# A change to a kernel

A Trainium2 kernel in raw Bass. Each change is traced through the code before it is run; then its result is given, and at the end why.

## The inputs

From the reference program:

~~~python
kernel_name = 'mk_prb_d2_jaxref_r8_e3fe69'
~~~

The reference program's inputs, by name, type and shape:

~~~text
L0_attn_x: float32 [8, 512, 128]
L0_attn_Wqkv: float32 [384, 128]
L0_attn_bqkv: float32 [384]
L0_attn_gq: float32 [128]
L0_attn_gk: float32 [128]
L0_attn_Wout: float32 [128, 128]
L0_attn_bout: float32 [128]
L0_attn_gout: float32 [128]
L0_ffn_weight: float32 [128, 128]
L0_ffn_bias: float32 [128]
L1_attn_key: float32 [256, 2, 128]
L1_attn_value: float32 [256, 2, 128]
L1_attn_mag_q: float32 []
L1_attn_dir_q: float32 [128, 128]
L1_attn_A_q: float32 [8, 128]
L1_attn_B_q: float32 [128, 8]
L1_attn_bias_q: float32 [128]
L1_attn_mag_v: float32 []
L1_attn_dir_v: float32 [128, 128]
L1_attn_A_v: float32 [8, 128]
L1_attn_B_v: float32 [128, 8]
L1_attn_bias_v: float32 [128]
L1_attn_k_w: float32 [128, 128]
L1_attn_k_b: float32 [128]
L1_attn_out_w: float32 [128, 128]
L1_attn_out_b: float32 [128]
L1_ffn_w_gate: float32 [16, 128]
L1_ffn_w1_e: float32 [16, 64, 128]
L1_ffn_w3_e: float32 [16, 64, 128]
L1_ffn_w2_e: float32 [16, 128, 64]
L1_ffn_w1_s: float32 [128, 128]
L1_ffn_w3_s: float32 [128, 128]
L1_ffn_w2_s: float32 [128, 128]
~~~

## The kernel

This version passes the check below. Parts that the changes do not touch are left out, as marked.

~~~python
from contextlib import ExitStack
import numpy as np
import concourse.bass as bass
from concourse import mybir
ALU = mybir.AluOpType
ACT = mybir.ActivationFunctionType
AX_X = mybir.AxisListType.X
F32 = mybir.dt.float32
F32R = mybir.dt.float32r
I32 = mybir.dt.int32
P = 128
NB, L, D = 8, 512, 128
NJ = L // P
NT = NB * NJ
H, HD = 16, 8
MXB = 32
NBLK = D // MXB
FP6_MAX = 7.5
FP6_MAGIC = 1.5 * 2.0 ** 20
NE, EF = 16, 64
NG, EG = 4, NE // 4
TOPG, TOPK = 2, 4
NH = NT // 2
NPAIR = 6
NS = NE * EF // P + 1
FW = NS * P
QKV = 3 * D
QKVG = QKV + NE
RANK = 8
LN_EPS = 1e-5
RMS_EPS = 1.1920929e-07
DEN_EPS = 1e-6
ROUTE_EPS = 1e-6
SCALE = HD ** -0.5
NSLOT = 2 * NJ
TH = NB // 2
NBIAS = QKV + 2 * D + QKVG
NROOT = 5 * NJ
NPART = (NS - 1) // 2
EXP_BITS = 0x7F800000
MARK = -2.0
NONE = -3.0
def build(nc, d, out):
    with ExitStack() as ctx:
        def sb(name, shape, dt=F32):
            return ctx.enter_context(nc.sbuf_tensor(name, shape, dt))
        early = ctx.enter_context(ExitStack())
        def sba(name, shape, dt=F32):
            return early.enter_context(nc.sbuf_tensor(name, shape, dt))
        def bank(name):
            return ctx.enter_context(nc.psum_tensor(name, [P, 512], F32))
        def sem(name):
            return ctx.enter_context(nc.semaphore(name))
        def bc(ap, axis, n):
            ap = ap.unsqueeze(axis)
            shape = list(ap.shape)
            shape[axis] = n
            return ap.to_broadcast(shape)
        def f32(ap):
            return ap.bitcast(F32)
        def after(eng, s, n):
            if isinstance(n, int) and n <= 0:
                return
            eng.wait_ge(s, n)
        x = sb("x", [P, NB, NJ, D])
        ident = sb("ident", [P, P])
        qkv2 = sb("qkv2", [P, NB, NJ, QKVG])
        xT_hi = sb("xT_hi", [P, NB, NJ, P], F32R)
        xT_lo = sb("xT_lo", [P, NB, NJ, P], F32R)
        w1_hi = sb("w1_hi", [P, FW], F32R)
        w1_lo = sb("w1_lo", [P, FW], F32R)
        w3_hi = sb("w3_hi", [P, FW], F32R)
        w3_lo = sb("w3_lo", [P, FW], F32R)
        w2 = sb("w2", [P, NS, D])
        wout2 = sb("wout2", [P, D])
        bout2 = sb("bout2", [P, 1])
        rope_c = sba("rope_c", [P, NJ, 2, D])
        rope_s = sba("rope_s", [P, NJ, 2, D])
        wqkv = sba("wqkv", [P, QKV])
        rope_a = sba("rope_a", [P, NJ, 2 * D])
        rope_b = sba("rope_b", [P, NJ, 2 * D])
        xn = sba("xn", [P, 2, NJ, D])
        xnT = sba("xnT", [P, NJ, P])
        mxy = sba("mxy", [P, NJ, D])
        mxm = sba("mxm", [P, NJ, D])
# ... lines 86 to 134 left out
        VN = ctx.enter_context(nc.psum_tensor("VN", [P, 1024], F32))
        ND1, Q2 = (bank(n) for n in ("ND1", "Q2"))
        VK, ND0 = VN[:, 0:512], VN[:, 512:1024]
        NUM_AT, NUM_STEP = 148, 184
        NUM = VN[:, NUM_AT:NUM_AT + NJ * NUM_STEP].rearrange("p (j f) -> p j f", f=NUM_STEP)[:, :, 0:D + H]
        QB = (Q0, Q1)
        table = nc.dram_tensor("comb_table", (NE, 2, NJ, TH, P), F32).ap()
        def tiles(b):
            return b[:, :].rearrange("p (j f) -> p j f", j=NJ)
        ld_x = [sem(f"ld_x{n}") for n in range(3)]
# ... lines 145 to 157 left out
        ld_w2 = sem("ld_w2")
# ... lines 159 to 187 left out
        LNV, RSQ = 2, 5
# ... lines 189 to 234 left out
        wsum = sb("wsum", [P, 2, NH])
        comb = sb("comb", [P, NT, NE])
        combT = sb("combT", [P, 2, 2, P])
        cw = sb("cw", [P, NPART, 2, TH * P])
        prod_qk = sb("prod_qk", [P, 2, NB, D])
        prod_pv = sb("prod_pv", [P, 2, D, NB])
        psum_p = sb("psum_p", [P, 2, TH, H])
        att = sb("att", [P, TH, D])
        attT = sb("attT", [P, TH, P])
        yT = sb("yT", [P, 2, TH, P])
        fin = sb("fin", [P, 2, TH, D])
        sg = sb("sg", [P, 512])
        sgc = sb("sgc", [P, 2, 512])
        hid = sb("hid", [P, 3, 512])
        scr = sb("scr", [P, 2, TH, H, NB])
        smax = sb("smax", [P, TH, H])
        prob = sb("prob", [P, TH, H, NB])
        r_sig = sem("r_sig")
        r_step = sem("r_step")
        comb_ready = sem("comb_ready")
        combT_ps = sem("combT_ps")
        combT_ready = sem("combT_ready")
        g_ps = sem("g_ps")
        u_ps = sem("u_ps")
        sg_ready = sem("sg_ready")
        sgc_ready = sem("sgc_ready")
        hid_ready = sem("hid_ready")
        y_ps = sem("y_ps")
        yT_ready = sem("yT_ready")
        qk_prod = sem("qk_prod")
        qk_red = sem("qk_red")
        s_max = sem("s_max")
        s_sub = sem("s_sub")
        p_ready = sem("p_ready")
        pv_prod = sem("pv_prod")
        pv_red = sem("pv_red")
        p_sum = sem("p_sum")
        att_ready = sem("att_ready")
        attT_ps = sem("attT_ps")
        attT_ready = sem("attT_ready")
        yback_ps = sem("yback_ps")
        fin_ready = sem("fin_ready")
        fin_free = sem("fin_free")
        stored = sem("stored")
        STEPS = NB + 4
        DEPTH = 5
        def chunk(i, k):
            c = i - k
            return c if not isinstance(i, int) or 0 <= c < NB else None
        def run(i, k, part):
            c = chunk(i, k)
            if c is not None:
                part(c)
        LAST_L1 = NB - 3
        def run_next(i, k, part):
            c = chunk(i, k)
            if c is not None and not (isinstance(c, int) and c >= LAST_L1):
                part(c)
        def run_end(i, k, part):
            c = chunk(i, k)
            if isinstance(c, int) and c >= LAST_L1:
                part(c)
        def l1_bank(c, j):
            if isinstance(c, int) and c >= LAST_L1:
                return (Q2, Q0, Q1)[(NJ * (c - LAST_L1) + j) % 3]
            return Q2
        def pipeline(eng, step, last_step=None):
            for i in range(STEPS - 1):
                step(i)
            (last_step or step)(STEPS - 1)
        def at(i, n):
            return isinstance(i, int) and i == n
        def after_first(i):
            return not isinstance(i, int) or i > 0
        def before_last(i):
            return not isinstance(i, int) or i < STEPS - 1
        def upto(c):
            return min(c, NB) if isinstance(c, int) else c
        SB = (ND0, ND1)
        NSLICE = NSLOT * NS
        BASE = (5, 14, 23, 31, 40, 48, 57, 65)
        LAST = BASE[NSLOT - 1] + 15
        COMB_AT = BASE[1] + 15
        ROUTE_AT = (7, 9, 11, 13, 15, 17, 19, 21)
        R_ROUTE = 11
        R_ABOVE = R_ROUTE + 3
        R_MASKED = R_ROUTE + 5
        sc_bank = Q2[:, 0:NH * NE].rearrange("p (t e) -> p t e", e=NE)
        def comb_bank(h):
            return (T0, Q2)[h]
        def side(n, s):
            return (n + s) % 2
        def routed_slice(s):
            return s - 1
        def place(n):
            return n % NJ, n // NJ
        def units(k):
            return [(u, k - BASE[u]) for u in range(NSLOT)]
        def blocks(t):
            return t[:, :, :].rearrange("p j (g f) -> p (j g) f", f=MXB)
        def settle(eng):
            eng.sem_inc(waited[eng.engine], 1)
        block = ctx.enter_context(nc.Block())
        @block.sync
        def _(sp):
            xv = d["x"].rearrange("b (j p) f -> p b j f", p=P)
            sp.dma_start(x[:, 0], xv[:, 0]).then_inc(ld_x[0], 16)
            for n, g in enumerate(("gq", "gk")):
                sp.dma_start(g_qk[:, n, :], d[g].partition_broadcast(P)).then_inc(ld_gain, 16)
            sp.dma_start(wqkv[:, :], d["wqkvT"]).then_inc(ld_w0, 16)
            sp.dma_start(rope_c[:, :, 0, :], d["c_cos"]).then_inc(ld_rope, 16)
# ... lines 346 to 356 left out
            sp.dma_start(wout[:, :], d["woutT"]).then_inc(ld_wout, 16)
            sp.dma_start(g_out[:, :], d["gout"].partition_broadcast(P)).then_inc(ld_wout, 16)
            sp.dma_start(x[:, 2:NB], xv[:, 2:NB]).then_inc(ld_x[2], 16)
            sp.dma_start(mag2[:, 0:1], d["mag_q"].partition_broadcast(P)).then_inc(ld_dora, 16)
            sp.dma_start(mag2[:, 1:2], d["mag_v"].partition_broadcast(P)).then_inc(ld_dora, 16)
            sp.dma_start(w_l1[:, D:2 * D], d["k_wT"]).then_inc(ld_dora, 16)
            sp.dma_start(w_l1[:, QKV:QKVG], d["w_gateT"]).then_inc(ld_dora, 16)
            sp.dma_start(wraw[:, 0:FW - P], d["w1T"]).then_inc(ld_w1, 16)
            sp.dma_start(wraw[:, FW - P:FW], d["w1sT"]).then_inc(ld_w1, 16)
            sp.dma_start(w3raw[:, 0:FW - P], d["w3T"]).then_inc(ld_w3, 16)
            sp.dma_start(w3raw[:, FW - P:FW], d["w3sT"]).then_inc(ld_w3, 16)
            sp.dma_start(w2[:, 0:NS - 1, :], d["w2T"].rearrange("(s p) h -> p s h", p=P)).then_inc(ld_w2, 16)
            sp.dma_start(w2[:, NS - 1, :], d["w2sT"]).then_inc(ld_w2, 16)
            sp.dma_start(wout2[:, :], d["wout2T"]).then_inc(ld_w2, 16)
            sp.dma_start(bout2[:, :], d["bout2"].rearrange("(p a) -> p a", a=1)).then_inc(ld_w2, 16)
            sp.sem_inc(fin_free, 2)
            ov = out.rearrange("b (j p) f -> p b j f", p=P)
            def keep_comb(half):
                sp.wait_ge(combT_ready, half + 1)
                settle(sp)
                for k in range(2):
                    for b in range(2):
                        sp.dma_start(table[:, half, :, 2 * k + b, :].rearrange("e j p -> j e p"),
                                     combT[NJ * NE * b:NJ * NE * (b + 1), half, k, :]).then_inc(comb_kept, 16)
            def spread(n, q):
                if n == NSLOT:
                    return
                after(sp, sgc_ready, (NS - 1) * (n - 1) + 2 * q + 2)
                settle(sp)
                for r in range(2):
                    j, half = place(n)
                    src = table[4 * q + r:4 * q + r + 3:2, half, j].rearrange("s b p -> s (b p)")
                    sp.dma_start(cw[64 * r:64 * r + 64, q], src.partition_broadcast(64)).then_inc(ld_cw[q], 16)
            def slot(n):
                if n == NJ - 1:
                    keep_comb(1)
                    sp.wait_ge(comb_kept, 128)
                spread(n + 1, 0)
                if n > 1:
                    store(n - 2)
                spread(n + 1, 1)
                spread(n + 1, 2)
                if n > 1:
                    stored_of(n - 2)
                spread(n + 1, 3)
            def store(n):
                sp.wait_ge(fin_ready, n + 1)
                settle(sp)
                j, half = place(n)
                sp.dma_start(ov[:, TH * half:TH * half + TH, j, :], fin[:, n % 2]).then_inc(stored, 16)
            def stored_of(n):
                sp.wait_ge(stored, 16 * n + 16)
                sp.sem_inc(fin_free, 1)
            keep_comb(0)
            sp.wait_ge(comb_kept, 64)
            for q in range(NPART):
                spread(0, q)
            for n in range(NSLOT):
                slot(n)
            for n in range(NSLOT - 2, NSLOT):
                store(n)
                stored_of(n)
        def exp_of(act):
            def run(n):
                act.wait_ge(s_sub, n + 1)
                after(act, pv_prod, TH * n)
                after(act, p_sum, 2 * n)
                act.activation(prob[:, :, :, :], scr[:, n % 2], ACT.Exp, scale=SCALE).then_inc(p_ready, 1)
            return run
        @block.scalar
        def _(act):
            act.dma_start(ident[:, :], d["c_ident"]).then_inc(ld_const, 16)
            act.dma_start(wd[:, :], d["w_ffn"]).then_inc(ld_wd, 16)
            act.dma_start(b_sel[:, :], d["c_bsel"]).then_inc(ld_const, 16)
# ... lines 431 to 433 left out
            def evac(dst, src, wait, free, signal, count=1):
                act.wait_ge(*wait)
                for f in free:
                    after(act, *f)
                act.activation(dst, src, ACT.Copy).then_inc(signal, count)
            def bias_high():
                act.wait_ge(ld_bias, 16 * 4)
                act.wait_ge(ld_const, 32)
                act.activation(b_hi.bitcast(F32R), b_raw, ACT.Copy, scale=b_sel[:, 0:1]).then_inc(b_hi_ready, 1)
            def vu_squares():
                act.wait_ge(vu_ready, 2)
                for n in range(2):
                    a = act.activation(vu_sq[:, n, :], w_l1[:, 2 * n * D:(2 * n + 1) * D], ACT.Square,
                                       accum_out=vu_ss[:, n:n + 1])
                a.then_inc(vu_sq_ready, 1)
            def vu_norm():
                act.wait_ge(vu_norm_ps, 1)
                act.activation(vu_n[:, 0, :], T1[:, 0:2], ACT.Sqrt).then_inc(vu_root, 1)
            def high_part(dst, src, *ready):
                act.wait_ge(*ready[:2])
                act.activation(dst, src, ACT.Copy).then_inc(ready[2], 1)
# ... lines 455 to 463 left out
            def normalise_tiles(dst, src, k, which):
                for j in which:
                    a = act.activation(dst[:, j, :], src[:, j, :], ACT.Identity, bias=shift[:, k, j:j + 1],
                                       scale=root[:, 4, k * NJ + j:k * NJ + j + 1])
                return a
            def xn_tiles(c):
                after(act, mx_y, c - 1)
                normalise_tiles(xn[:, c % 2], x[:, c], 0, range(NJ)).then_inc(xn_ready, 1)
            def xn2_tiles(half):
                return lambda c: normalise_tiles(xn2, x[:, c], 1, (2 * half, 2 * half + 1)).then_inc(xn2_ready, 1)
            def xnT_evac(c):
                evac(xnT[:, :, :], tiles(T0), (xnT_ps, c + 1), [], xnT_ready)
            def xdT_evac(c):
                evac(xdT[:, :, :], tiles(T1), (xdT_ps, c + 1), [(ffn_ps, c)], xdT_ready)
            def qfT_evac(c):
                act.wait_ge(qfT_ps, c + 1)
                act.activation(qfT[:, :, :], tiles(T1), ACT.Relu).then_inc(qfT_ready, 1)
            def attnT_evac(c):
                evac(attnT[:, :, :], tiles(T0), (attnT_ps, c + 1), [], attnT_ready)
            def xn2T_hi_evac(c):
                evac(xT_hi[:, c], tiles(T1), (xn2T_ps, c + 1), [], xn2T_hi)
# ... lines 485 to 495 left out
            def out_squares(c):
                act.wait_ge(out_ps, c + 1)
                for j in range(NJ):
                    a = act.activation(sq_dump[:, j, :], ND0[:, j * D:(j + 1) * D], ACT.Square,
                                       accum_out=ss[:, 2 * NJ + j:2 * NJ + j + 1])
                a.then_inc(out_sq, 1)
            def l1_tile(j):
                def part(c):
                    evac(qkv2[:, c, j, :], l1_bank(c, j)[:, 0:QKVG], (l1_ps, NJ * c + j + 1), [], l1_kept)
                return part
            def sigmoid(h):
                act.wait_ge(l1_kept, NH * (h + 1))
                b = slice(TH * h, TH * h + TH)
                src = qkv2[:, b, :, QKV:QKVG].rearrange("p b j e -> p (b j) e")
                act.activation(sc[:, NH * h:NH * h + NH, :], src, ACT.Sigmoid).then_inc(r_sig, 1)
                if h == 1:
                    act.activation(sc_bank, src, ACT.Sigmoid).then_inc(r_sig, 1)
            def norms_rooted(i):
                act.wait_ge(ln_value, LNV * (i + 1))
                act.wait_ge(rms_value, i + 1)
                act.activation(root[:, 1, :], root[:, 0, :], ACT.Sqrt).then_inc(rooted, 1)
# ... lines 517 to 561 left out
            def combT_evac(h):
                act.wait_ge(combT_ps, h + 1)
                act.activation(combT[:, h], comb_bank(h)[:, 0:2 * P].rearrange("p (k f) -> p k f", k=2), ACT.Copy)\
                    .then_inc(combT_ready, 1)
# ... lines 566 to 582 left out
            def gate(n, s):
                act.wait_ge(g_ps, NS * n + s + 1)
                if s >= 3:
                    act.wait_ge(sgc_ready, (NS - 1) * n + s - 2)
                else:
                    after(act, hid_ready, NS * n + s - 1)
                gated = SB[side(n, s)] if s > 0 else sg
                act.activation(gated[:, :], QB[side(n, s)][:, :], ACT.Silu).then_inc(sg_ready, 1)
            def attT_evac(u):
                evac(attT[:, :, :], tiles(Q2), (attT_ps, u + 1), [(yback_ps, u)], attT_ready)
            def yT_evac(n):
                if n == 0:
                    return
                act.wait_ge(y_ps, NS * n)
                after(act, yback_ps, n - 2)
                act.activation(yT[:, (n - 1) % 2], tiles(VK), ACT.Identity, bias=bout2[:, 0:1]).then_inc(yT_ready, 1)
            act.wait_ge(ld_w2, 64)
            for k in range(LAST):
                n, s = divmod(k, NS)
                if k < NSLICE:
                    gate(n, s)
                for u, p in units(k):
                    if p == 1:
                        exp_done(u)
                    if p == 8:
                        attT_evac(u)
                if k == COMB_AT:
                    combT_evac(1)
                if s == 1 and n <= NSLOT:
                    yT_evac(n)
        @block.gpsimd
        def _(pool):
            pool.memset(ones_raw[:, :], 1.0).then_inc(ones_set, 1)
            pool.memset(v_ext[:, :, D:D + H], 1.0).then_inc(ones_set, 1)
            pool.memset(f32(bias2[:, :]), 0.0).then_inc(bias_zeroed, 1)
            at = 0
            for name, w in (("bqkv", QKV), ("bout", D), ("bffn", D)):
                pool.dma_start(b_raw[:, at:at + w], d[name].partition_broadcast(2)).then_inc(ld_bias, 16)
                at += w
            pool.dma_start(b_raw[:, at:at + QKVG], d["bl1"].partition_broadcast(2)).then_inc(ld_bias, 16)
            def weight_rounded():
                wb = wd[:, :].rearrange("p (g f) -> p g f", f=MXB)
                m0, m1, m2 = (wmx[:, n * D:(n + 1) * D] for n in range(3))
                pool.wait_ge(wd_magic, 1)
                pool.tensor_tensor(m2, m0, m1, ALU.add).then_inc(wd_round, 1)
                pool.wait_ge(wd_round, 1)
                pool.tensor_tensor(m2, m2, m1, ALU.subtract).then_inc(wd_round, 1)
# ... lines 630 to 632 left out
            def mx_over_scale(c):
                pool.wait_ge(xn_ready, c + 1)
                pool.wait_ge(mx_scale, 3 * c + 3)
                pool.tensor_tensor(blocks(mxy), blocks(xn[:, c % 2]), bc(amax[:, 2, :], 2, MXB), ALU.mult)\
                    .then_inc(mx_y, 1)
            def mx_round(c):
                pool.wait_ge(mx_m, 2 * c + 2)
                pool.tensor_tensor(mxy[:, :, :], mxy[:, :, :], mxm[:, :, :], ALU.add).then_inc(mx_q, 1)
                pool.wait_ge(mx_q, 2 * c + 1)
                pool.tensor_tensor(mxy[:, :, :], mxy[:, :, :], mxm[:, :, :], ALU.subtract).then_inc(mx_q, 1)
# ... lines 643 to 646 left out
            def rope_add(c):
                after(pool, feat_ready, c)
                after(pool, qfT_ps, c)
                for h in range(2):
                    js = slice(2 * h, 2 * h + 2)
                    pool.wait_ge(qkv_rope, NJ * c + 2 * h + 2)
                    pool.tensor_tensor(rope_ab[:, js].rearrange("p j n f -> p j (n f)"), rope_a[:, js, :],
                                       rope_b[:, js, :], ALU.add).then_inc(rope_sum, 1)
            def residual(c):
                pool.wait_ge(l0_ready, c + 1)
                settle(pool)
                pool.tensor_tensor(x[:, c], x[:, c], l0_sum[:, :, :], ALU.add).then_inc(x1_ready, 1)
            def low_part(dst, src, hi, hi_ready, ready):
                pool.wait_ge(hi_ready, 1)
                pool.tensor_tensor(dst, src, f32(hi), ALU.subtract).then_inc(ready, 1)
# ... lines 662 to 673 left out
            pipeline(pool, step)
            def product_qk(n, t, j, half):
                after(pool, qk_red, TH * n + t - 1)
                settle(pool)
                pool.tensor_tensor(prod_qk[:, t % 2], bc(qkv2[:, TH * half + t, j, 0:D], 1, NB),
                                   qkv2[:, :, j, D:2 * D], ALU.mult).then_inc(qk_prod, 1)
            def products_pv(n, j):
                pool.wait_ge(p_ready, n + 1)
                for t in range(TH):
                    u = TH * n + t
                    after(pool, pv_red, u - 1)
                    settle(pool)
                    pool.tensor_tensor(
                        prod_pv[:, t % 2].rearrange("p (h e) b -> p b h e", e=HD),
                        bc(prob[:, t].rearrange("p h b -> p b h"), 3, HD),
                        qkv2[:, :, j, 2 * D:QKV].rearrange("p b (h e) -> p b h e", e=HD),
                        ALU.mult).then_inc(pv_prod, 1)
# ... lines 691 to 694 left out
            def normalise(n):
                pool.wait_ge(p_sum, 2 * n + 2)
                pool.wait_ge(pv_red, TH * n + TH)
                heads = lambda a: a[:, :, :].rearrange("p t (h e) -> p t h e", e=HD)
                pool.tensor_tensor(heads(att), heads(att), bc(psum_p[:, 1], 3, HD), ALU.mult)\
                    .then_inc(att_ready, 1)
            def less_max(n):
                pool.wait_ge(s_max, n + 1)
                pool.tensor_tensor(scr[:, n % 2], scr[:, n % 2], bc(smax[:, :, :], 3, NB), ALU.subtract)\
                    .then_inc(s_sub, 1)
            def unit(n):
                def next_qk(t):
                    if n + 1 < NSLOT:
                        product_qk(n + 1, t, *place(n + 1))
                next_qk(0)
                less_max(n)
                next_qk(1)
                products_pv(n, n % NJ)
                next_qk(2)
                next_qk(3)
                normalise(n)
            for n in range(NSLOT):
                unit(n)
        @block.tensor
        def _(pe):
            def transposes(bank_, src, n=NJ, rows=P, signal=None):
                for j in range(n):
                    t = pe.transpose(bank_[0:rows, j * P:(j + 1) * P], src(j), ident[:, :])
                t.then_inc(signal, 1)
            def mm(o, lhsT, rhs, start, stop):
                return pe.matmul(o, lhsT, rhs, start=start, stop=stop)
            pe.wait_ge(ld_const, 32)
            pe.wait_ge(ones_set, 2)
            def weights_l1():
                pe.wait_ge(wd_ready, 1)
                pe.transpose(ND1[:, 0:P], wd[:, :], ident[:, :]).then_inc(wdT_ps, 1)
                pe.wait_ge(ld_dora, 160)
                for n in range(2):
                    t = mm(ND0[:, n * D:(n + 1) * D], A2[:, n, :], B2[:, n, :], True, True)
                t.then_inc(vu_ps, 1)
            def vu_norm():
                pe.wait_ge(vu_sq_ready, 1)
                mm(T1[:, 0:2], ones_raw[:, :], vu_ss[:, :], True, True).then_inc(vu_norm_ps, 1)
            def xd_transposes(c):
                pe.wait_ge(xd_ready, c + 1)
                if at(c, 1):
                    pe.wait_ge(vu_root, 1)
                transposes(T1, lambda j: xd[:, j, :], signal=xdT_ps)
            def xn_transposes(c):
                pe.wait_ge(xn_ready, c + 1)
                after(pe, attnT_ready, c - 1)
                transposes(T0, lambda j: xn[:, c % 2, j, :], signal=xnT_ps)
            def qf_transposes(c):
                pe.wait_ge(rope_sum, 2 * c + 2)
                pe.wait_ge(xdT_ready, c + 1)
                transposes(T1, lambda j: rope_ab[:, j, 0, :], signal=qfT_ps)
            def value_product(c):
                pe.wait_ge(qkv_act, NJ * c + NJ)
                pe.wait_ge(feat_ready, c + 1)
                for j in range(NJ):
                    t = mm(VK[:, 0:D + H], kf[:, j, :], v_ext[:, j, :], j == 0, j == NJ - 1)
                t.then_inc(vk_ps, 1)
            def xn2_transposes(i):
                def part(c):
                    pe.wait_ge(xn2_ready, 2 * c + 2)
                    pe.wait_ge(qfT_ready, upto(i - 1))
                    transposes(T1, lambda j: xn2[:, j, :], signal=xn2T_ps)
                return part
            def qkv_tile(j):
                def part(c):
# ... lines 765 to 771 left out
                    mm(q[:, 0:QKV], ones2[:, :], bias_qkv, True, False)
                    mm(q[:, 0:QKV], xnT[:, j, :], wqkv[:, :], False, True).then_inc(qkv_ps, 1)
                return part
            def numerators(c):
                pe.wait_ge(vk_ready, c + 1)
                pe.wait_ge(qfT_ready, c + 1)
                after(pe, proj_scaled, c)
                for j in range(NJ):
                    t = mm(NUM[:, j, :], qfT[:, j, :], vk_bd[:, :], True, True)
                t.then_inc(num_ps, 1)
            def attn_transposes(i):
                def part(c):
                    pe.wait_ge(attn_ready, c + 1)
                    pe.wait_ge(xnT_ready, upto(i))
                    transposes(T0, lambda j: attn[:, j, :], signal=attnT_ps)
                return part
            def output_product(c):
                pe.wait_ge(attnT_ready, c + 1)
                if c == 0:
                    pe.wait_ge(ld_wout, 32)
                mm(ND0[:, :], ones2[:, :], bc(bias_out, 1, NJ), True, False)
                for j in range(NJ):
                    t = mm(ND0[:, j * D:(j + 1) * D], attnT[:, j, :], wout[:, :], False, j == NJ - 1)
                t.then_inc(out_ps, 1)
# ... lines 796 to 804 left out
            def l1_tile(j):
                def part(c):
# ... lines 807 to 818 left out
                    mm(q[:, 0:QKVG], xT_hi[:, c, j, :], wl1_lo[:, :], False, False)
                    mm(q[:, 0:QKVG], xT_lo[:, c, j, :], wl1_hi[:, :], False, True).then_inc(l1_ps, 1)
                return part
            def comb_transposes(h):
                pe.wait_ge(comb_ready, h + 1)
                transposes(comb_bank(h), lambda k: comb[:, NH * h + 2 * NJ * k:NH * h + 2 * NJ * (k + 1), :]
                           .rearrange("p t e -> p (t e)"), n=2, signal=combT_ps)
# ... lines 826 to 853 left out
            pe.wait_ge(combT_ready, 1)
            pe.wait_ge(l1_kept, NT - 1)
            pe.wait_ge(w1_ready, 1)
            pe.wait_ge(w3_ready, 1)
            pe.wait_ge(ld_w2, 64)
            UB = (T0, T1)
            def down(n, s):
                pe.wait_ge(hid_ready, NS * n + s + 1)
                if s == 0:
                    after(pe, yT_ready, n)
                mm(VK[:, :], w2[:, routed_slice(s) % NS, :], hid[:, s % 3, :], s == 0, s == NS - 1).then_inc(y_ps, 1)
            def down_two_before(n, s):
                if s >= 2:
                    down(n, s - 2)
                elif n > 0:
                    down(n - 1, NS - 2 + s)
            def attention_transposes(n):
                pe.wait_ge(att_ready, n + 1)
                after(pe, fin_ready, n)
                transposes(Q2, lambda t: att[:, t, :], signal=attT_ps)
            def output_back(n):
                pe.wait_ge(yT_ready, n + 1)
                pe.wait_ge(attT_ready, n + 1)
                for t in range(TH):
                    pe.matmul(Q2[:, t * P:(t + 1) * P], yT[:, n % 2, t, :], ident[:, :], is_transpose=True, start=True,
                              stop=False)
                    m = mm(Q2[:, t * P:(t + 1) * P], attT[:, t, :], wout2[:, :], False, True)
                m.then_inc(yback_ps, 1)
            def gate_and_up(n, s):
                j, half = place(n)
                hi = xT_hi[:, TH * half:TH * half + TH, j, :]
                lo = xT_lo[:, TH * half:TH * half + TH, j, :]
                at = routed_slice(s) % NS
                w = slice(at * P, (at + 1) * P)
                if n == 0 and s == 1:
                    pe.wait_ge(l1_kept, NT)
                after(pe, sg_ready, NS * n + s - 1)
                g = QB[side(n, s)]
                mm(g[:, :], w1_hi[:, w], hi, True, False)
                mm(g[:, :], w1_hi[:, w], lo, False, False)
                mm(g[:, :], w1_lo[:, w], hi, False, True).then_inc(g_ps, 1)
                after(pe, hid_ready, NS * n + s - 1)
                u = UB[side(n, s)]
                mm(u[:, :], w3_hi[:, w], hi, True, False)
                mm(u[:, :], w3_hi[:, w], lo, False, False)
                mm(u[:, :], w3_lo[:, w], hi, False, True).then_inc(u_ps, 1)
            for k in range(LAST):
                n, s = divmod(k, NS)
                if k < NSLICE:
                    gate_and_up(n, s)
                if k < NSLICE + 2:
                    down_two_before(n, s)
                for u, p in units(k):
                    if p == 11:
                        output_back(u)
                    if p == 8:
                        if u == 0:
                            pe.wait_ge(r_step, R_MASKED)
                        if u == 2:
                            pe.wait_ge(combT_ready, 2)
                        attention_transposes(u)
                if k == COMB_AT:
                    pe.wait_ge(fin_ready, 2)
                    comb_transposes(1)
        @block.vector
        def _(dve):
            V = nc.vector
            def stats(k, signal):
                def part(c):
                    if k == 0 and isinstance(c, int):
                        dve.wait_ge(ld_x[min(c, 2)], 16)
                    if k == 1:
                        dve.wait_ge(x1_ready, c + 1)
                    for j in range(NJ):
                        t = V.bn_stats(bst[:, k, j, :], x[:, c, j, :])
                    t.then_inc(signal, 1)
                return part
            def ln_values(i):
# ... lines 932 to 938 left out
                V.tensor_scalar(root[:, 0, 0:2 * NJ].rearrange("p (n j) -> p n j", j=NJ), mv[:, :, :, 1], LN_EPS,
                                None, ALU.add).then_inc(ln_value, 1)
            def rms_values(i):
                run(i, 1, lambda c: dve.wait_ge(qkv_act, NJ * c + NJ))
                run(i, 2, lambda c: dve.wait_ge(out_sq, c + 1))
                V.tensor_scalar(root[:, 0, 2 * NJ:NROOT], ss[:, :], 1.0 / D, RMS_EPS, ALU.mult, ALU.add)\
                    .then_inc(rms_value, 1)
# ... lines 946 to 964 left out
                def done(ins):
                    ins.then_inc(w_step, 1)
                    k[0] += 1
                    dve.wait_ge(w_step, k[0])
# ... lines 969 to 979 left out
            def bias_rows():
                dve.wait_ge(b_hi_ready, 1)
                dve.wait_ge(ld_const, 32)
                dve.wait_ge(bias_zeroed, 1)
                V.scalar_tensor_tensor(bias2[0:2, :], b_raw, b_sel[:, 1:2], b_hi, ALU.mult, ALU.add)\
                    .then_inc(bias_ready, 1)
# ... lines 986 to 999 left out
            def vu_sum():
                dve.wait_ge(vu_ps, 1)
                dve.wait_ge(ld_dora, 160)
                for n in range(2):
                    V.tensor_tensor(w_l1[:, 2 * n * D:(2 * n + 1) * D], dir2[:, n, :], ND0[:, n * D:(n + 1) * D],
                                    ALU.add).then_inc(vu_ready, 1)
            def vu_scaled(k):
                dve.wait_ge(vu_root, 1)
                V.tensor_scalar(vu_n[:, 1, :], vu_n[:, 0, :], 1e-8, None, ALU.add).then_inc(w_step, 1)
                dve.wait_ge(w_step, k + 1)
                V.reciprocal(vu_n[:, 2, :], vu_n[:, 1, :]).then_inc(w_step, 1)
# ... lines 1011 to 1017 left out
            def low_part(dst, src, hi, hi_ready, ready):
                dve.wait_ge(hi_ready, 1)
                V.tensor_tensor(dst, src, f32(hi), ALU.subtract).then_inc(ready, 1)
# ... lines 1021 to 1029 left out
            def pairs_of(ap):
                return ap.rearrange("p (f r) -> p f r", r=2)
            def mx_maxima(c):
                dve.wait_ge(xn_ready, c + 1)
                V.tensor_reduce(amax[:, 0, :], blocks(xn[:, c % 2]), AX_X, ALU.max, apply_absolute_value=True)\
                    .then_inc(mx_scale, 1)
            def mx_scales(c):
                dve.wait_ge(mx_scale, 3 * c + 1)
                V.tensor_scalar(amax[:, 1, :], amax[:, 0, :], 1.0 / FP6_MAX, 1e-30, ALU.mult, ALU.max)\
                    .then_inc(mx_scale, 1)
                dve.wait_ge(mx_scale, 3 * c + 2)
                V.reciprocal(amax[:, 2, :], amax[:, 1, :]).then_inc(mx_scale, 1)
            def mx_magic(c):
                dve.wait_ge(mx_y, c + 1)
                V.tensor_scalar(mxm[:, :, :].bitcast(I32), mxy[:, :, :].bitcast(I32), EXP_BITS, None,
                                ALU.bitwise_and).then_inc(mx_m, 1)
                dve.wait_ge(mx_m, 2 * c + 1)
                V.tensor_scalar(mxm[:, :, :], mxm[:, :, :], 1.0, FP6_MAGIC, ALU.max, ALU.mult)\
                    .then_inc(mx_m, 1)
            def rope_tile(j):
                def part(c):
                    q = QB[j % 2]
                    dve.wait_ge(qkv_ps, NJ * c + j + 1)
                    V.tensor_tensor(rope_a[:, j, :], q[:, 0:2 * D],
                                    rope_c[:, j].rearrange("p n f -> p (n f)"), ALU.mult)
                    V.tensor_tensor(pairs_of(rope_b[:, j, :]), pairs_of(q[:, 0:2 * D])[:, :, ::-1],
                                    pairs_of(rope_s[:, j].rearrange("p n f -> p (n f)")), ALU.mult)\
                        .then_inc(qkv_rope, 1)
                return part
            def qk_norms(r):
                return root[:, r, 2 * NJ:4 * NJ].rearrange("p (j n) -> p j n", n=2)
            def features(c):
                dve.wait_ge(rope_sum, 2 * c + 2)
                V.scalar_tensor_tensor(kf[:, :, :], rope_ab[:, :, 1, :], 0.0,
                                       bc(qk_norms(4)[:, :, 1], 2, D), ALU.max, ALU.mult)\
                    .then_inc(feat_ready, 1)
            def head_blocks(c):
                dve.wait_ge(vk_ps, c + 1)
                if c == 0:
                    dve.wait_ge(ld_mask, 32)
                V.tensor_tensor(vk_bd[:, :], VK[:, 0:D + H], headmask[:, :], ALU.mult).then_inc(vk_ready, 1)
            def attention(c):
                dve.wait_ge(num_ps, c + 1)
                V.scalar_tensor_tensor(den[:, 0], bc(qk_norms(1)[:, :, 0], 2, H), DEN_EPS, NUM[:, :, D:D + H],
                                       ALU.mult, ALU.add).then_inc(den_step, 1)
                dve.wait_ge(den_step, 2 * c + 1)
                V.reciprocal(den[:, 1], den[:, 0]).then_inc(den_step, 1)
                dve.wait_ge(den_step, 2 * c + 2)
                V.tensor_tensor(attn[:, :, :].rearrange("p j (h e) -> p j h e", e=HD),
                                NUM[:, :, 0:D].rearrange("p j (h e) -> p j h e", e=HD),
                                bc(den[:, 1], 3, HD), ALU.mult).then_inc(attn_ready, 1)
            def projection_scaled(c):
                if c == 0:
                    dve.wait_ge(ld_wout, 32)
                for j in range(NJ):
                    t = V.scalar_tensor_tensor(l0_sum[:, j, :], ND0[:, j * D:(j + 1) * D],
                                               root[:, 4, 4 * NJ + j:4 * NJ + j + 1], g_out[:, :],
                                               ALU.mult, ALU.mult)
                t.then_inc(proj_scaled, 1)
            def plus_ffn(c):
                dve.wait_ge(proj_scaled, c + 1)
                dve.wait_ge(ffn_ps, c + 1)
                V.tensor_tensor(l0_sum[:, :, :], l0_sum[:, :, :], tiles(ND1), ALU.add).then_inc(l0_ready, 1)
            def xn2T_lo_part(c):
                dve.wait_ge(xn2T_hi, c + 1)
                V.tensor_tensor(xT_lo[:, c], tiles(T1), f32(xT_hi[:, c]), ALU.subtract)\
                    .then_inc(xn2T_lo, 1)
            r_done = [0]
            def step_of(ins):
                ins.then_inc(r_step, 1)
                r_done[0] += 1
            def routed():
                dve.wait_ge(r_step, r_done[0])
            def by_group(a):
                return a.rearrange("p t (g e) -> p (t g) e", e=EG)
            def scores_of(h):
                return sc[:, NH * h:NH * h + NH, :]
            def route_pairs(h):
                dve.wait_ge(r_sig, h + 1)
                s4 = by_group(scores_of(h))
                V.tensor_tensor(pairs[:, :, 0:3], s4[:, :, 0:3], s4[:, :, 1:4], ALU.add)
                V.tensor_tensor(pairs[:, :, 3:5], s4[:, :, 0:2], s4[:, :, 2:4], ALU.add)
                step_of(V.tensor_tensor(pairs[:, :, 5:6], s4[:, :, 0:1], s4[:, :, 3:4], ALU.add))
            def route_groups(h):
                routed()
                if h == 0:
                    V.memset(above[:, :, :, :], 0.5 - TOPG)
                    V.memset(wsel[:, :, NE:NE + 1], ROUTE_EPS)
                step_of(V.tensor_reduce(gs[:, :], pairs[:, :, :], AX_X, ALU.max))
# ... lines 1119 to 1128 left out
            def route_limits(h):
                routed()
                step_of(V.tensor_reduce(rank[:, :], above[:, :, :, :].rearrange("p t g f -> p (t g) f"), AX_X, ALU.add))
            def route_masked(h):
                routed()
                if h == 1:
                    dve.wait_ge(r_sig, 3)
                scores = (scores_of(0), sc_bank)[h]
                step_of(V.scalar_tensor_tensor(by_group(masked[:, :, :]), bc(rank[:, :], 2, EG), -3.0,
                                               by_group(scores), ALU.mult, ALU.min))
            def route_top(h):
                routed()
                for t in range(NH):
                    m = V.max(top[:, t, :], masked[:, t, :])
                step_of(m)
                routed()
                step_of(V.memset(top[:, :, TOPK:8], NONE))
            def route_chosen(h, part, parts):
                if part == 0:
                    routed()
                for t in range(NH // parts * part, NH // parts * (part + 1)):
                    m = V.match_replace(chosen[:, t, :], top[:, t, :], masked[:, t, :], MARK)
                if part == parts - 1:
                    step_of(m)
            def route_weights(h):
                routed()
                step_of(V.scalar_tensor_tensor(wsel[:, :, 0:NE], chosen[:, :, :], MARK,
                                               sc[:, NH * h:NH * h + NH, :], ALU.is_equal, ALU.mult))
            def route_sums(h):
                routed()
                step_of(V.tensor_reduce(wsum[:, 0, :], wsel[:, :, :], AX_X, ALU.add))
            def route_parts(h):
                routed()
                step_of(V.reciprocal(wsum[:, 1, :], wsum[:, 0, :]))
            def route_comb(h):
                routed()
                V.tensor_tensor(comb[:, NH * h:NH * h + NH, :], wsel[:, :, 0:NE], bc(wsum[:, 1, :], 2, NE), ALU.mult)\
                    .then_inc(comb_ready, 1)
# ... lines 1167 to 1216 left out
            def scores(n, t):
                u = TH * n + t
                dve.wait_ge(qk_prod, u + 1)
                if t == 0:
                    after(dve, p_ready, n - 1)
                V.tensor_reduce(scr[:, n % 2, t].rearrange("p h b -> p b h"), prod_qk[:, t % 2].rearrange("p b (h e) -> p b h e", e=HD), AX_X,
                                ALU.add).then_inc(qk_red, 1)
            def row_max(n):
                dve.wait_ge(qk_red, TH * n + TH)
                V.tensor_reduce(smax[:, :, :], scr[:, n % 2], AX_X, ALU.max)\
                    .then_inc(s_max, 1)
            def values(n, t):
                u = TH * n + t
                dve.wait_ge(pv_prod, u + 1)
                if t == 0:
                    after(dve, attT_ps, n)
                V.tensor_reduce(att[:, t], prod_pv[:, t % 2], AX_X, ALU.add)\
                    .then_inc(pv_red, 1)
            def sum_of_p(n):
                dve.wait_ge(p_ready, n + 1)
                after(dve, att_ready, n)
                V.tensor_reduce(psum_p[:, 0], prob[:, :, :, :], AX_X, ALU.add)\
                    .then_inc(p_sum, 1)
            def over_sum(n):
                dve.wait_ge(p_sum, 2 * n + 1)
                V.reciprocal(psum_p[:, 1], psum_p[:, 0]).then_inc(p_sum, 1)
            pipeline(dve, step)
            UB = (T0, T1)
            def weighted(n, s, k):
                if s > 0:
                    r = routed_slice(s)
                    dve.wait_ge(sg_ready, NS * n + s + 1)
                    if r % 2 == 0:
                        dve.wait_ge(ld_cw[r // 2], 32 * (n + 1))
                    V.tensor_tensor(sgc[:, k, :], SB[k][:, :], cw[:, r // 2, r % 2, :], ALU.mult)\
                        .then_inc(sgc_ready, 1)
            def hidden(n, s, k):
                if s > 0:
                    dve.wait_ge(sgc_ready, (NS - 1) * n + s)
                else:
                    dve.wait_ge(sg_ready, NS * n + s + 1)
                dve.wait_ge(u_ps, NS * n + s + 1)
                after(dve, y_ps, NS * n + s - 2)
                src = sgc[:, k, :] if s > 0 else sg[:, :]
                V.tensor_tensor(hid[:, s % 3, :], UB[k][:, :], src, ALU.mult)\
                    .then_inc(hid_ready, 1)
            def residual(n):
                j, half = place(n)
                dve.wait_ge(yback_ps, n + 1)
                dve.wait_ge(fin_free, n + 1)
                V.tensor_tensor(fin[:, n % 2], x[:, TH * half:TH * half + TH, j, :], tiles(Q2), ALU.add)\
                    .then_inc(fin_ready, 1)
            def attention_of(u, p):
                first = (-4, -3, -2, -1) if u == 0 else (-8, -7, -2, -1)
                if p in first:
                    scores(u, first.index(p))
                if p == 0:
                    row_max(u)
                if p == 2:
                    sum_of_p(u)
                if p == 3:
                    over_sum(u)
                if 3 <= p < 3 + TH:
                    values(u, p - 3)
                if p == 13:
                    residual(u)
            def route_second(k):
                if k == 1:
                    route_top(1)
                if k in ROUTE_AT:
                    route_chosen(1, ROUTE_AT.index(k), len(ROUTE_AT))
                if k == 23:
                    route_weights(1)
                if k == 24:
                    route_sums(1)
                if k == 25:
                    route_parts(1)
                if k == 26:
                    assert r_done[0] == 2 * R_ROUTE
                    route_comb(1)
            route_pairs(1)
            route_groups(1)
            route_above(1)
            for k in range(LAST):
                n, s = divmod(k, NS)
                if k < NSLICE:
                    weighted(n, s, side(n, s))
                for u, p in units(k):
                    attention_of(u, p)
                route_second(k)
                if k < NSLICE:
                    hidden(n, s, side(n, s))
                if k == 0:
                    route_limits(1)
                    route_masked(1)
                    assert r_done[0] == R_MASKED
def constants():
# ... lines 1314 to 1316 left out
    lay = lambda a: np.ascontiguousarray(np.tile(a, (1, H)).reshape(NJ, P, D).transpose(1, 0, 2)).astype(f)
# ... lines 1318 to 1328 left out
def kernel(**inputs):
# ... lines 1330 to 1353 left out
    d = {k: nc.dram_tensor(f"in_{k}", v.shape, mybir.dt.from_np(v.dtype), kind="ExternalInput").ap()
         for k, v in arrays.items()}
    out = nc.dram_tensor("out_x", (NB, L, D), F32, kind="ExternalOutput").ap()
# ... lines 1357 to 1360 left out
~~~

## The check

Each version is built for the chip and then run in the instruction-level simulator with its race detector on. The run must end, and the outputs must be finite and agree with the reference within bounds. A version can fail by a data race, a semaphore race, a deadlock, NaN or inf, wrong values, a read of memory that it has not written, or a refusal by the build. The simulator fills memory that was never written with NaN and refuses most reads of bytes that still belong to an earlier tile.

## Change 1, to the kernel above

~~~diff
--- before.py
+++ after.py
@@ -73,7 +73,7 @@
         w3_lo = sb("w3_lo", [P, FW], F32R)
         w2 = sb("w2", [P, NS, D])
         wout2 = sb("wout2", [P, D])
-        bout2 = sb("bout2", [P, 1])
+        bout2 = sb("bout2", [P, D])
         rope_c = sba("rope_c", [P, NJ, 2, D])
         rope_s = sba("rope_s", [P, NJ, 2, D])
         wqkv = sba("wqkv", [P, QKV])
@@ -241,7 +241,6 @@
         psum_p = sb("psum_p", [P, 2, TH, H])
         att = sb("att", [P, TH, D])
         attT = sb("attT", [P, TH, P])
-        yT = sb("yT", [P, 2, TH, P])
         fin = sb("fin", [P, 2, TH, D])
         sg = sb("sg", [P, 512])
         sgc = sb("sgc", [P, 2, 512])
@@ -260,7 +259,8 @@
         sgc_ready = sem("sgc_ready")
         hid_ready = sem("hid_ready")
         y_ps = sem("y_ps")
-        yT_ready = sem("yT_ready")
+        y_added = sem("y_added")
+        x_biased = sem("x_biased")
         qk_prod = sem("qk_prod")
         qk_red = sem("qk_red")
         s_max = sem("s_max")
@@ -312,8 +312,9 @@
             return min(c, NB) if isinstance(c, int) else c
         SB = (ND0, ND1)
         NSLICE = NSLOT * NS
-        BASE = (5, 14, 23, 31, 40, 48, 57, 65)
-        LAST = BASE[NSLOT - 1] + 15
+        BASE = (5, 14, 23, 31, 40, 48, 57, 64)
+        LAST = BASE[NSLOT - 1] + 12
+        END = NSLOT - 1
         COMB_AT = BASE[1] + 15
         ROUTE_AT = (7, 9, 11, 13, 15, 17, 19, 21)
         R_ROUTE = 11
@@ -368,7 +369,7 @@
             sp.dma_start(w2[:, 0:NS - 1, :], d["w2T"].rearrange("(s p) h -> p s h", p=P)).then_inc(ld_w2, 16)
             sp.dma_start(w2[:, NS - 1, :], d["w2sT"]).then_inc(ld_w2, 16)
             sp.dma_start(wout2[:, :], d["wout2T"]).then_inc(ld_w2, 16)
-            sp.dma_start(bout2[:, :], d["bout2"].rearrange("(p a) -> p a", a=1)).then_inc(ld_w2, 16)
+            sp.dma_start(bout2[:, :], d["bout2"].partition_broadcast(P)).then_inc(ld_w2, 16)
             sp.sem_inc(fin_free, 2)
             ov = out.rearrange("b (j p) f -> p b j f", p=P)
             def keep_comb(half):
@@ -413,9 +414,15 @@
                 spread(0, q)
             for n in range(NSLOT):
                 slot(n)
-            for n in range(NSLOT - 2, NSLOT):
-                store(n)
-                stored_of(n)
+            store(END - 1)
+            j, half = place(END)
+            for h in range(2):
+                sp.wait_ge(fin_ready, END + 1 + h)
+                settle(sp)
+                ts = slice(TH // 2 * h, TH // 2 * (h + 1))
+                sp.dma_start(ov[:, TH * half + TH // 2 * h:TH * half + TH // 2 * (h + 1), j, :], fin[:, END % 2, ts])\
+                    .then_inc(stored, 16)
+            sp.wait_ge(stored, 16 * (NSLOT + 1))
         def exp_of(act):
             def run(n):
                 act.wait_ge(s_sub, n + 1)
@@ -590,12 +597,6 @@
                 act.activation(gated[:, :], QB[side(n, s)][:, :], ACT.Silu).then_inc(sg_ready, 1)
             def attT_evac(u):
                 evac(attT[:, :, :], tiles(Q2), (attT_ps, u + 1), [(yback_ps, u)], attT_ready)
-            def yT_evac(n):
-                if n == 0:
-                    return
-                act.wait_ge(y_ps, NS * n)
-                after(act, yback_ps, n - 2)
-                act.activation(yT[:, (n - 1) % 2], tiles(VK), ACT.Identity, bias=bout2[:, 0:1]).then_inc(yT_ready, 1)
             act.wait_ge(ld_w2, 64)
             for k in range(LAST):
                 n, s = divmod(k, NS)
@@ -608,8 +609,6 @@
                         attT_evac(u)
                 if k == COMB_AT:
                     combT_evac(1)
-                if s == 1 and n <= NSLOT:
-                    yT_evac(n)
         @block.gpsimd
         def _(pool):
             pool.memset(ones_raw[:, :], 1.0).then_inc(ones_set, 1)
@@ -702,11 +701,19 @@
                 pool.wait_ge(s_max, n + 1)
                 pool.tensor_tensor(scr[:, n % 2], scr[:, n % 2], bc(smax[:, :, :], 3, NB), ALU.subtract)\
                     .then_inc(s_sub, 1)
+            def biased(n):
+                j, half = place(n)
+                b = slice(TH * half, TH * half + TH)
+                if n == 0:
+                    pool.wait_ge(ld_w2, 64)
+                pool.tensor_tensor(x[:, b, j, :], x[:, b, j, :], bc(bout2[:, :], 1, TH), ALU.add)\
+                    .then_inc(x_biased, 1)
             def unit(n):
                 def next_qk(t):
                     if n + 1 < NSLOT:
                         product_qk(n + 1, t, *place(n + 1))
                 next_qk(0)
+                biased(n)
                 less_max(n)
                 next_qk(1)
                 products_pv(n, n % NJ)
@@ -860,8 +867,11 @@
             def down(n, s):
                 pe.wait_ge(hid_ready, NS * n + s + 1)
                 if s == 0:
-                    after(pe, yT_ready, n)
-                mm(VK[:, :], w2[:, routed_slice(s) % NS, :], hid[:, s % 3, :], s == 0, s == NS - 1).then_inc(y_ps, 1)
+                    after(pe, y_added, n)
+                for t in range(TH):
+                    m = mm(VK[:, t * P:(t + 1) * P], hid[:, s % 3, t * P:(t + 1) * P], w2[:, routed_slice(s) % NS, :],
+                           s == 0 and t == 0, s == NS - 1 and n < END and t == TH - 1)
+                m.then_inc(y_ps, 1)
             def down_two_before(n, s):
                 if s >= 2:
                     down(n, s - 2)
@@ -871,13 +881,16 @@
                 pe.wait_ge(att_ready, n + 1)
                 after(pe, fin_ready, n)
                 transposes(Q2, lambda t: att[:, t, :], signal=attT_ps)
-            def output_back(n):
-                pe.wait_ge(yT_ready, n + 1)
+            def attention_product(n):
                 pe.wait_ge(attT_ready, n + 1)
                 for t in range(TH):
-                    pe.matmul(Q2[:, t * P:(t + 1) * P], yT[:, n % 2, t, :], ident[:, :], is_transpose=True, start=True,
-                              stop=False)
-                    m = mm(Q2[:, t * P:(t + 1) * P], attT[:, t, :], wout2[:, :], False, True)
+                    o = slice(t * P, (t + 1) * P)
+                    if n < END:
+                        m = mm(Q2[:, o], attT[:, t, :], wout2[:, :], True, True)
+                    else:
+                        m = mm(VK[:, o], attT[:, t, :], wout2[:, :], False, t == TH - 1)
+                    if n == END and t == TH // 2 - 1:
+                        m.then_inc(yback_ps, 1)
                 m.then_inc(yback_ps, 1)
             def gate_and_up(n, s):
                 j, half = place(n)
@@ -904,8 +917,8 @@
                 if k < NSLICE + 2:
                     down_two_before(n, s)
                 for u, p in units(k):
-                    if p == 11:
-                        output_back(u)
+                    if p == (9 if u == END else 11):
+                        attention_product(u)
                     if p == 8:
                         if u == 0:
                             pe.wait_ge(r_step, R_MASKED)
@@ -1260,14 +1273,28 @@
                 src = sgc[:, k, :] if s > 0 else sg[:, :]
                 V.tensor_tensor(hid[:, s % 3, :], UB[k][:, :], src, ALU.mult)\
                     .then_inc(hid_ready, 1)
-            def residual(n):
+            def experts_added(n):
                 j, half = place(n)
+                dve.wait_ge(y_ps, NS * n + NS)
+                dve.wait_ge(x_biased, n + 1)
+                dve.wait_ge(fin_free, n + 1)
+                V.tensor_tensor(fin[:, n % 2], x[:, TH * half:TH * half + TH, j, :], tiles(VK), ALU.add)\
+                    .then_inc(y_added, 1)
+            def attention_added(n):
                 dve.wait_ge(yback_ps, n + 1)
+                dve.wait_ge(y_added, n + 1)
+                V.tensor_tensor(fin[:, n % 2], fin[:, n % 2], tiles(Q2), ALU.add).then_inc(fin_ready, 1)
+            def both_added(n):
+                j, half = place(n)
+                dve.wait_ge(x_biased, n + 1)
                 dve.wait_ge(fin_free, n + 1)
-                V.tensor_tensor(fin[:, n % 2], x[:, TH * half:TH * half + TH, j, :], tiles(Q2), ALU.add)\
-                    .then_inc(fin_ready, 1)
+                for h in range(2):
+                    dve.wait_ge(yback_ps, n + 1 + h)
+                    ts = slice(TH // 2 * h, TH // 2 * h + TH // 2)
+                    V.tensor_tensor(fin[:, n % 2, ts], x[:, TH * half + TH // 2 * h:TH * half + TH // 2 * (h + 1), j, :],
+                                    tiles(VK)[:, ts], ALU.add).then_inc(fin_ready, 1)
             def attention_of(u, p):
-                first = (-4, -3, -2, -1) if u == 0 else (-8, -7, -2, -1)
+                first = (-4, -3, -2, -1) if u == 0 else (-7, -6, -1, 0) if u == END else (-8, -7, -2, -1)
                 if p in first:
                     scores(u, first.index(p))
                 if p == 0:
@@ -1278,8 +1305,10 @@
                     over_sum(u)
                 if 3 <= p < 3 + TH:
                     values(u, p - 3)
-                if p == 13:
-                    residual(u)
+                if u < END and p == 13:
+                    attention_added(u)
+                if u == END and p == 10:
+                    both_added(u)
             def route_second(k):
                 if k == 1:
                     route_top(1)
@@ -1301,6 +1330,8 @@
                 n, s = divmod(k, NS)
                 if k < NSLICE:
                     weighted(n, s, side(n, s))
+                if s == 2 and 0 < n < NSLOT:
+                    experts_added(n - 1)
                 for u, p in units(k):
                     attention_of(u, p)
                 route_second(k)
~~~

### Trace

1. Hunks in order.
- `bout2` goes from [P,1] to [P,D]; `yT` (4096 bytes per partition) goes.
- Semaphore `yT_ready` goes; `y_added` and `x_biased` come.
- `BASE[7]` 65 to 64, `LAST` 80 to 76, `END = 7`.
- The `bout2` load becomes a partition broadcast.
- Sync tail: `store(END - 1)`, two half stores of `fin`, one wait on `stored`.
- ScalarE loses `yT_evac`.
- GpSimd gains `biased(n)`, in place on `x`.
- `down` makes four token-major products into VK, its start gate now `y_added`.
- `output_back` becomes `attention_product`: Q2 for n < 7, VK for n = 7, where `yback_ps` rises twice.
- VectorE: `residual` splits into `experts_added`, `attention_added` and `both_added`; the score positions of unit 7 change.

2. Operands of `down`. lhsT is `hid[:, s % 3, t*P:(t+1)*P]`, 128 features by 128 tokens; rhs is `w2[:, slice, :]`, 128 features by 128 outputs. The result is tokens by D in VK columns 128t to 128t+127. The columns of `hid` follow `xT_hi[:, TH*half:..., j, :]`, so t is the batch, matching `fin[P, TH, D]`. Shapes and layout agree.

3. Does one start per bank suffice? Only s = 0, t = 0 starts. The Trainium skill's PSUM page says first_mm clears the bits of the whole 2 KiB bank over the written quadrants, so t = 1 to 3 at s = 0 overwrite and later slices add. For n = 7, `attention_product` adds with start False after `down(7, 8)`. Both are issued at k = 73, `down_two_before` first, and matmuls complete in order. The sums are right.

4. Bias. `bout2` is one-dimensional (the old `"(p a) -> p a"` view), so the broadcast fills [128,128]. Four loads give `ld_w2` 64, which `biased(0)` awaits. `biased(n)` adds it once to `x[:, b, j, :]`. Could a layer-1 reader of `x` still run? Unit 0's products consumed all batches of `qkv2`, which derive from `xn2`; those ScalarE reads precede them. Later reads await `x_biased` n+1.

5. VK hand-over for n < 7. `experts_added(n)` runs at k = 9(n+1)+2: 11 for n = 0, 38 for n = 3, 65 for n = 6. It waits `y_ps` 9n+9; the last increment is `down(n, 8)` at k = 9n+10. `down(n+1, 0)` at k = 9n+11 waits `y_added` n+1. VectorE does `weighted(n+1, 2)` first, and its gate product is issued before that `down`. No cycle forms.

6. `attention_added(n)` runs at 18, 27, 36, 44, 53, 61, 70, each after its `experts_added`, and waits `y_added`. `attention_transposes(n)` waits `fin_ready` n, so Q2 is not overwritten early.

7. `fin_free` is now needed earlier. `experts_added(2)` at k = 29 needs 3, from `stored_of(0)` in `slot(2)`. That needs `fin_ready` 1 (k = 18) and `sgc_ready` up to 22, reached in slice slot 2 (k = 18 to 26). For n = 6 at k = 65, `stored_of(4)` needs `fin_ready` 5 from k = 53. Unit 7 needs 8, given by `stored_of(5)` in `slot(7)`. This closes.

8. Unit 7 positions. Scores at 64-7, 64-6, 64-1, 64+0 are k = 57, 58, 63, 64, the old ones. `row_max` at p = 0 follows `scores(7, 3)` in the same call. `values(7, 0)` at k = 67 needs `attT_ps` 7, from the transposes at k = 65. `both_added` is at k = 74, below 76.

9. Final counts. `fin_ready` is 7 after unit 6, then 8 and 9; Sync waits 8 and 9. `stored` gets seven whole and two half stores, 9 × 16 = 144 = `16 * (NSLOT + 1)`. `yback_ps` is 7 after unit 6, then 8 after t = 1 and 9 after t = 3; `both_added` waits 8 and 9. All match.

10. Space: `bout2` adds 508 bytes and `yT` frees 4096. Later tensors move, but the allocation reset is not printed, so no overlap can be asserted.

11. What may run beside the first half of `both_added`? At h = 0 it waits `yback_ps` 8 and reads `tiles(VK)[:, 0:2]`, columns 0 to 255 of VK. The increment sits on t = 1: `if n == END and t == TH // 2 - 1: m.then_inc(yback_ps, 1)`. The PE goes straight on with t = 2 and t = 3, `mm(VK[:, o], ...)`, columns 256 to 511. VK is `VN[:, 0:512]`, 2048 bytes: one bank. The columns differ, so no byte races, but bank and all four quadrants are shared.

12. Does anything order that read against t = 2 and t = 3? The PE has no wait between t = 1 and t = 2, and `attT_ready` 8 was already met. VectorE's other waits, `x_biased` 8 and `fin_free` 8, are normally met by then. The read is released exactly when the next two writes start. The PSUM page states that a TensorE write and a VectorE read on one bank and quadrant collide even at disjoint columns, and asks for a guard by bank.

13. Does the old tail already do this? Its `residual` waited `yback_ps` after t = 3, so the bank was at rest. `experts_added` also waits for the whole slice. `head_blocks` reads VK before `numerators`, which waits `vk_ready`. The overlap is new.

14. The first half is also read before the group's stop at t = 3. The skill allows a synchronised read of a partial sum on hardware, so the values stand there; the bank overlap remains.

15. Weighing: counts, layout, bias and deadlock checks close. The one unordered pair is VectorE's read of VK's first half against the PE's t = 2 and t = 3 writes to that bank. The forecast is a PSUM bank conflict at the last slot; the doubt is whether the detector objects when the columns are disjoint.

Verdict before the run: it fails with a data race (chance of passing: 45 in 100).

### Result

The version failed with a data race.

~~~text
PsumBankConflict: PSUM bank conflict (core 0): DVE READ(VN) and the earlier PE WRITE(VN) both use PSUM bank 4, partitions 0-31, and nothing orders them: the earlier instruction is PE instruction #1288 and engine DVE is only synchronized with PE instructions through #1286.
Prior Instruction I-3196 :  PE Matmult out=[dt.float32@VN_set+384:[[1024, 128], [1, 128]]] in=[dt.float32@wout2_set:[[128, 128], [1, 128]], dt.float32@attT_set+384:[[512, 128], [1, 128]]] start_tensor_calc=False stop_tensor_calc=True tile_size=(128, 128) tile_position=(0, 0)  update:S[yback_ps]++1
Current Instruction I-4761 : DVE TensorTensor wait:S[yback_ps]>=8 out=[dt.float32@fin_set+512:[[1024, 128], [1, 256]]] in=[dt.float32@x_set+2432:[[4096, 128], [512, 2], [1, 128]], dt.float32@VN_set:[[1024, 128], [1, 256]]] op=AluOpType.add  update:S[fin_ready]++1
~~~

## Trying a fix

Steps 11 and 12 found it: DVE I-4761 waits `yback_ps` 8, which covers PE #1286 (t = 1); #1288, I-3196 at `attT_set+384`, is t = 3 in the same VN bank. The first read must also await 9, the last product's increment.

~~~diff
--- before.py
+++ after.py
@@ -1290,5 +1290,5 @@
                 dve.wait_ge(fin_free, n + 1)
                 for h in range(2):
-                    dve.wait_ge(yback_ps, n + 1 + h)
+                    dve.wait_ge(yback_ps, n + 2)
                     ts = slice(TH // 2 * h, TH // 2 * h + TH // 2)
                     V.tensor_tensor(fin[:, n % 2, ts], x[:, TH * half + TH // 2 * h:TH * half + TH // 2 * (h + 1), j, :],
~~~

For n = 7 both adds now wait `yback_ps` 9, reached only after t = 3, so VK's bank is at rest for either read. Seven increments from units 0 to 6 plus two make 9, so the wait can be met. The PE needs nothing from these adds, so no cycle arises. The two half adds and half stores stay. The remaining risk is a fault in the final stores, whose counts 8, 9 and 144 still agree. Chance of passing: 93 in 100.

The patched version passed the check.

The run confirms that no fault is left for the check once both adds wait for the last product; the patched version was not run on a chip. The patch cures the overlap and gives up the intended start of the first add beside t = 2 and t = 3. Both half adds and half stores stay. The increment after t = 1 now releases no printed wait by itself and is only counted in the 9; by the printed waits, dropping it and waiting for 8 would do equally.

## Why change 1 failed

The deciding rule is in the Trainium skill's PSUM page: guard PSUM by bank and quadrant, not by address. That page measured a TensorE write against a VectorE read as a hardware collision, disjoint columns included, with mostly wrong data for the reader. The early release invites that overlap on a chip too (this kernel not run there). Before the change, one increment after the last product protected the read.

The trace in hindsight. The forecast was right. Steps 11 and 12 decided it, and both hold. The result settles the doubt in step 15: the detector objects although the columns are disjoint. The counts of step 9 hold as well, and the patched version still relies on them, save that both adds now wait for 9.

Step 10 left the allocation reset open because its lines are left out. Step 12's "normally met", said of VectorE's other waits, needed no proof, since the fault is a missing order.

To carry over. When a change signals part of a group of matmuls so that VectorE or ScalarE can start on a PSUM tensor early, check whether the matmuls still to come write the same bank and quadrants; disjoint columns do not make the access safe.
